# A change to a kernel

A Trainium2 kernel in raw Bass. Each change is traced through the code before it is run; then its result is given, and at the end why.

## The inputs

From the reference program:

~~~python
kernel_name = 'mk_audio_tower_d1_tok_audfeat1024_r4_538192'
~~~

The reference program's inputs, by name, type and shape:

~~~text
x: float32 [16, 128, 250]
L0_tok_w_emb: float32 [256, 128]
L0_tok_b_emb: float32 [256]
L0_tok_w1: float32 [512, 256]
L0_tok_b1: float32 [512]
L0_tok_w2: float32 [256, 512]
L0_tok_b2: float32 [256]
L0_tok_gamma: float32 [256]
L0_tok_beta: float32 [256]
L0_attn_W_dq: float32 [128, 256]
L0_attn_W_uq: float32 [256, 128]
L0_attn_W_dkv: float32 [128, 256]
L0_attn_W_uk: float32 [256, 128]
L0_attn_W_uv: float32 [256, 128]
L0_attn_W_o: float32 [256, 256]
L0_ffn_w1: float32 [1024, 256]
L0_ffn_b1: float32 [1024]
L0_ffn_w2: float32 [256, 1024]
L0_ffn_b2: float32 [256]
~~~

## The kernel

This version passes the check below. Parts that the changes do not touch are left out, as marked.

~~~python
from contextlib import ExitStack
import concourse.bass as bass
from concourse import mybir
F32 = mybir.dt.float32
BF16 = mybir.dt.bfloat16
I16 = mybir.dt.int16
ALU = mybir.AluOpType
ACT = mybir.ActivationFunctionType
AX = mybir.AxisListType
BATCHES, FEAT_IN, SEQ = 16, 128, 250
DIM, HIDDEN, FFN = 256, 512, 1024
HEADS = 16
HEAD_DIM = DIM // HEADS
LATENT = 128
P = 128
TILES = 2
TT = SEQ // TILES
COLS = 256
KC = DIM // P
HC = HIDDEN // P
FC = FFN // P
# ... lines 22 to 35 left out
BLOCK = 500
BLOCK_TILES = BLOCK // TT
BLOCKS = BATCHES * SEQ // BLOCK
SLOT = 32
# ... lines 40 to 54 left out
def build(nc, x, w_emb, w_emb_t, b_emb, b_emb_row, w1_t, b1, w2_t, b2, gamma, beta, w_dq, w_uq_t, w_dkv_t, w_uk, w_uv,
          w_o_t, f_w1_t, f_b1, f_w2_t, f_b2, out):
    with ExitStack() as whole:
        def keep(name, shape, dt=F32):
            return whole.enter_context(nc.sbuf_tensor(name, shape, dt))
        def sem(name):
            return whole.enter_context(nc.semaphore(name))
        h2 = keep("h2", [TT, BATCHES * TILES, DIM])
        n2_rows = keep("n2_rows", [P, BATCHES * TILES, DIM])
# ... lines 64 to 68 left out
        f_w2q = keep("f_w2q", [P, FC, DIM], BF16)
        f_b1_col = keep("f_b1_col", [P, FC])
        f_b2_row = keep("f_b2_row", [TT, DIM])
        w_range = keep("w_range", [P, 2])
        attention(nc, whole, sem, x, w_emb, w_emb_t, b_emb, b_emb_row, w1_t, b1, w2_t, b2, gamma, beta, w_dq, w_uq_t,
                  w_dkv_t, w_uk, w_uv, w_o_t, f_w1_t, f_b1, f_w2_t, f_b2,
                  h2, n2_rows, n2_absmax, ident, ident_bf, ones, f_w1q, f_w2q, f_b1_col, f_b2_row, w_range)
        feed_forward(nc, sem, h2, n2_rows, n2_absmax, ident, ident_bf, ones, f_w1q, f_w2q, f_b1_col, f_b2_row,
                     w_range, out)
def attention(nc, whole, sem, x, w_emb, w_emb_t, b_emb, b_emb_row, w1_t, b1, w2_t, b2, gamma, beta, w_dq, w_uq_t,
              w_dkv_t, w_uk, w_uv, w_o_t, f_w1_t, f_b1, f_w2_t, f_b2,
              h2, n2_rows, n2_absmax, ident, ident_bf, ones, f_w1q, f_w2q, f_b1_col, f_b2_row, w_range):
    with ExitStack() as ctx:
        def sb(name, shape, dt=F32):
            return ctx.enter_context(nc.sbuf_tensor(name, shape, dt))
# ... lines 84 to 132 left out
        half = BATCHES * TILES // 2
        quarter = half // 2
        raw_w1 = n2_rows[:, half:half + quarter, :].rearrange("p t d -> p (t d)")
        raw_w2 = n2_rows[:, half + quarter:, :].rearrange("p t d -> p (t d)")
        w_absmax = sb("w_absmax", [P, 2])
        w_inv = sb("w_inv", [P, 2])
        early = n2_rows
# ... lines 140 to 148 left out
        bias_rows = h2[0:PARTS, half:half + 2, :]
        bias_rest = [h2[0:PARTS, half + 2 + 2 * i:half + 4 + 2 * i, :] for i in range(2)]
        bias_part = [h2[0:PARTS, half + 6 + i, :].bitcast(BF16).rearrange("p (b n) -> p b n", b=2)
                     for i in range(PARTS)]
        bank_a = [ctx.enter_context(nc.psum_tensor(f"bank_a{i}", [P, 512], F32)) for i in range(2)]
        ps_s = ctx.enter_context(nc.psum_tensor("ps_s", [P, 3, 512], F32))
        ps_t = ctx.enter_context(nc.psum_tensor("ps_t", [P, 2, 512], F32))
        ps_y = ctx.enter_context(nc.psum_tensor("ps_y", [P, 512], F32))
        max_t_all = ps_t[:, 0, 384:512].bitcast(BF16).rearrange("p (t n) -> p t n", t=TILES)
        max_t_view = max_t_all[MAX_ROW:MAX_ROW + MAX_ROWS, :, :]
        hid_bank = [bank_a[1], bank_a[0]]
        qk_bank = [bank_a[1], bank_a[0]]
        row_bank = [bank_a[1], ps_y]
        logit_bank = bank_a[0]
        emb_bank = bank_a[1]
        norm_bank = bank_a[1]
        latent_bank = bank_a[0]
        value_bank = bank_a[1]
        b = [Batch(n) for n in range(BATCHES)]
        s_x = [sem(f"s_x{i}") for i in range(4)]
        s_w_hx = sem("s_w_hx")
        s_w_emb = sem("s_w_emb")
        s_b_hx = sem("s_b_hx")
        s_w_tok = sem("s_w_tok")
        s_w_att = sem("s_w_att")
        s_w_ffn = sem("s_w_ffn")
        s_bias = sem("s_bias")
        s_const = sem("s_const")
        s_pad = sem("s_pad")
        s_slots = sem("s_slots")
        s_hx_mm = sem("s_hx_mm")
        s_hx = sem("s_hx")
        s_pre_mm = sem("s_pre_mm")
        s_pre_ev = sem("s_pre_ev")
        s_wq = sem("s_wq")
        s_ints = sem("s_ints")
        s_wred = sem("s_wred")
        s_spread = sem("s_spread")
        s_spread_mm = sem("s_spread_mm")
        s_pick = sem("s_pick")
        s_parts = sem("s_parts")
        s_hid_mm = [sem(f"s_hid_mm{i}") for i in range(2)]
        s_hid = [sem(f"s_hid{i}") for i in range(2)]
        s_emb_tok = sem("s_emb_tok")
        s_logit_mm = sem("s_logit_mm")
        s_gate_neg = sem("s_gate_neg")
        s_gate_exp = sem("s_gate_exp")
        s_y_gated = sem("s_y_gated")
        s_bnw = [sem(f"s_bnw{i}") for i in range(3)]
        s_mvw = [sem(f"s_mvw{i}") for i in range(3)]
        s_eps2 = sem("s_eps2")
        s_var = [sem(f"s_var{i}") for i in range(3)]
# ... lines 201 to 212 left out
        s_rest = [sem(f"s_rest{i}") for i in range(2)]
        s_part2 = [sem(f"s_part2_{i}") for i in range(2)]
        s_part3 = [sem(f"s_part3_{i}") for i in range(2)]
        s_values = sem("s_values")
        s_stack = [sem(f"s_stack{i}") for i in range(STACKS)]
        s_score_mm = sem("s_score_mm")
        s_score_max = sem("s_score_max")
        s_neg_hi = sem("s_neg_hi")
        s_neg_max = sem("s_neg_max")
        s_max_t = sem("s_max_t")
        s_max_row = sem("s_max_row")
        s_max_rows = sem("s_max_rows")
        s_shift_mm = sem("s_shift_mm")
        s_exp = sem("s_exp")
        s_pv = sem("s_pv")
        s_yt = sem("s_yt")
        s_y_tok = [sem(f"s_y_tok{i}") for i in range(2)]
        s_recip = [sem(f"s_recip{i}") for i in range(2)]
        s_attn = [sem(f"s_attn{i}") for i in range(2)]
        s_h2 = sem("s_h2")
# ... lines 233 to 239 stand in the diff
        def _(sp):
            sp.dma_start(w_emb_rows[:, :, :], w_emb.rearrange("(c p) l -> p c l", p=P)).then_inc(s_w_hx, 16)
            sp.dma_start(x_sb[:, 0:1, :], x[0:1].rearrange("b l t -> l b t")).then_inc(s_x[0], 16)
            sp.dma_start(b_emb_col[:, :], b_emb).then_inc(s_b_hx, 16)
            sp.dma_start(b1_col[:, :], b1).then_inc(s_b_hx, 16)
            for i, src in enumerate((b_emb_row, b2)):
                sp.dma_start(bias_rows[:, i, :], src.rearrange("(a n) -> a n", a=1).broadcast_to([PARTS, DIM]))\
                    .then_inc(s_bias, 16)
            sp.dma_start(w2_sb[:, :, :], w2_t.rearrange("(c p) n -> p c n", p=P)).then_inc(s_w_tok, 16)
            for row, src in ((gamma_row, gamma), (beta_row, beta)):
                sp.dma_start(row[:, :], src.rearrange("(a n) -> a n", a=1).broadcast_to([TT, DIM]))\
                    .then_inc(s_w_tok, 16)
            sp.dma_start(w_uv_sb, w_uv.rearrange("(c p) n -> p c n", p=P)).then_inc(s_w_att, 16)
            sp.dma_start(w_o_sb, w_o_t.rearrange("(c p) n -> p c n", p=P)).then_inc(s_w_att, 16)
            sp.dma_start(w_dkv_sb[:, :, :], w_dkv_t.rearrange("(c p) n -> p c n", p=P)).then_inc(s_w_att, 16)
            for n, (lo, hi) in enumerate(((1, 4), (4, 10), (10, BATCHES))):
                sp.dma_start(x_sb[:, lo:hi, :], x[lo:hi].rearrange("b l t -> l b t")).then_inc(s_x[n + 1], 16)
            sp.dma_start(raw_w1, f_w1_t.rearrange("(c p) n -> p c n", p=P)).then_inc(s_w_ffn, 16)
            sp.dma_start(raw_w2, f_w2_t.rearrange("(c p) n -> p c n", p=P)).then_inc(s_w_ffn, 16)
            sp.dma_start(f_b1_col[:, :], f_b1).then_inc(s_w_ffn, 16)
            sp.dma_start(f_b2_row[:, :], f_b2.rearrange("(a n) -> a n", a=1).broadcast_to([TT, DIM]))\
                .then_inc(s_w_ffn, 16)
            def stacked(b, side, part, there):
                wait(sp, s_shift_mm, (b.n - STACKS + 1) * HEADS)
                wait(sp, there[side], b.n + 1)
                for t in range(TERMS):
                    if (Q_PART, K_PART)[side][t] == part:
                        stack = (q_stack, k_stack)[side][b.third]
                        sp.dma_start(stack[t * HEAD_DIM:(t + 1) * HEAD_DIM, :, :],
                                     parts[:, side, part, :, :]).then_inc(s_stack[b.third], 16)
            def fill():
# ... lines 271 to 274 left out
                stacked(b[0], 0, 2, s_part3)
                stacked(b[0], 1, 2, s_part3)
# ... lines 277 to 280 left out
                stacked(b[1], 0, 2, s_part3)
                stacked(b[1], 1, 2, s_part3)
# ... lines 283 to 285 left out
                stacked(b[2], 1, 2, s_part3)
                stacked(b[2], 0, 2, s_part3)
# ... lines 288 to 290 left out
                stacked(b[3], 0, 2, s_part3)
                stacked(b[3], 1, 0, s_part1)
                stacked(b[3], 1, 1, s_part2)
                stacked(b[3], 1, 2, s_part3)
                stacked(b[4], 0, 0, s_part1)
                stacked(b[4], 0, 1, s_part2)
                stacked(b[4], 0, 2, s_part3)
                stacked(b[4], 1, 0, s_part1)
                stacked(b[4], 1, 1, s_part2)
                stacked(b[4], 1, 2, s_part3)
            def step(p0, p1, p2, p3, p4):
                stacked(p0, 0, 0, s_part1)
                stacked(p0, 0, 1, s_part2)
                stacked(p0, 0, 2, s_part3)
                stacked(p0, 1, 0, s_part1)
                stacked(p0, 1, 1, s_part2)
                stacked(p0, 1, 2, s_part3)
            def drain():
# ... lines 309 to 311 left out
                stacked(b[15], 0, 2, s_part3)
                stacked(b[15], 1, 1, s_part2)
                stacked(b[15], 1, 2, s_part3)
            schedule(fill, step, range(5, 15), drain)
        @block.gpsimd
        def _(pool):
# ... lines 318 to 334 left out
            for m in (ident, ident_bf):
                pool.affine_select(out=m[:, :], in_=m[:, :], compare_op=ALU.not_equal, fill=1.0, base=0,
                                   pattern=[[-1, P]], channel_multiplier=1).then_inc(s_const, 1)
            pool.affine_select(out=causal[:, :], in_=causal[:, :], compare_op=ALU.is_ge, fill=MASKED, base=TT,
                               pattern=[[-1, SEQ]], channel_multiplier=1).then_inc(s_const, 1)
            pool.affine_select(out=diagonal[:, :, :], in_=diagonal[:, :, :], compare_op=ALU.is_ge, fill=MASKED,
                               base=0, pattern=[[0, 2], [1, TT]], channel_multiplier=-1).then_inc(s_const, 1)
            pool.wait_ge(s_const, N_CONST)
            for i in range(2):
                pool.memset(values[i][:, :, :, HEAD_DIM + 1:SLOT], 0.0).then_inc(s_slots, 1)
                pool.memset(values[i][:, :, :, HEAD_DIM:HEAD_DIM + 1], 1.0).then_inc(s_slots, 1)
            pool.wait_ge(s_slots, 4)
            def inverse_root(b, which):
                wait(pool, s_var[which], b.n + 1)
                if which < 2:
                    wait(pool, (s_h1, s_n1)[which], 2 * b.n)
                else:
                    wait(pool, s_n2, 2 * b.n)
                pool.tensor_tensor(rstd[:, which, :], var_eps[:, which, :], minus_half[:, :], ALU.pow)\
                    .then_inc(s_rstd[which], 1)
                if which > 0:
                    wait(pool, s_rstd[which], b.n + 1)
                    pool.tensor_tensor(shift[:, which, :], neg_mean[:, which, :], rstd[:, which, :], ALU.mult)\
                        .then_inc(s_shift[which], 1)
            def third_part(b, side):
                wait(pool, s_part2[side], b.n + 1)
                pool.tensor_tensor(parts[:, side, 2, :, 0:SEQ], rest[:, side, :, :],
                                   parts[:, side, 1, :, 0:SEQ], ALU.subtract).then_inc(s_part3[side], 1)
            def fill():
                inverse_root(b[0], 0)
                inverse_root(b[0], 1)
                inverse_root(b[1], 0)
                third_part(b[0], 1)
                third_part(b[0], 0)
                inverse_root(b[1], 1)
                inverse_root(b[2], 0)
                third_part(b[1], 1)
                third_part(b[1], 0)
                inverse_root(b[2], 1)
                third_part(b[2], 1)
                inverse_root(b[3], 0)
                third_part(b[2], 0)
                inverse_root(b[3], 1)
                inverse_root(b[0], 2)
                third_part(b[3], 0)
                third_part(b[3], 1)
            def step(p0, p1, p2, p3, p4):
                inverse_root(p1, 0)
                inverse_root(p1, 1)
                inverse_root(p4, 2)
                third_part(p1, 0)
                third_part(p1, 1)
            def drain():
                inverse_root(b[14], 0)
                inverse_root(b[14], 1)
                inverse_root(b[11], 2)
                third_part(b[14], 0)
                inverse_root(b[15], 0)
                third_part(b[14], 1)
                inverse_root(b[15], 1)
                third_part(b[15], 0)
                third_part(b[15], 1)
                inverse_root(b[12], 2)
                inverse_root(b[13], 2)
                inverse_root(b[14], 2)
# ... lines 400 to 402 left out
        def _(act):
# ... lines 404 to 408 left out
            def rounded_weights(n):
                if n == 0:
                    act.wait_ge(s_const, N_CONST)
                    act.wait_ge(s_wq, 3)
                raw = (raw_w1, raw_w2)[n]
                act.activation(raw, raw, ACT.Identity, bias=round_col[:, :],
                               scale=w_inv[:, n:n + 1]).then_inc(s_wq, 1)
            def integer_weights(n):
                raw, ints = ((raw_w1, f_w1q), (raw_w2, f_w2q))[n]
                act.wait_ge(s_wq, 4 + n)
                act.activation(ints[:, :, :], raw.rearrange("p (c n) -> p c n", c=ints.shape[1]),
                               ACT.Identity, bias=minus_round[:, :]).then_inc(s_ints, 1)
            def hidden(b, pair):
                if is_first(b):
                    act.wait_ge(s_hx, N_HX)
# ... lines 424 to 447 left out
                act.activation(n1_t[:, :, :], norm_bank[:, 0:KC * SEQ], ACT.Copy).then_inc(s_n1t, 1)
            def latent(b):
                wait(act, s_c_mm, b.n + 1)
                wait(act, s_v_mm, b.n)
                wait(act, s_qk_mm[1], b.n)
                act.activation(c_t[:, :], latent_bank[:, 0:SEQ], ACT.Copy).then_inc(s_c, 1)
            def first_part(b, side):
                wait(act, s_qk_mm[side], b.n + 1)
                wait(act, s_stack[(b.n - 1) % STACKS], 16 * STACK_DMAS * ((b.n - 1) // STACKS + 1))
                act.activation(parts[:, side, 0, :, 0:SEQ], qk_bank[side][:, 0:KC * SEQ], ACT.Copy)\
                    .then_inc(s_part1[side], 1)
            def second_part(b, side):
                wait(act, s_rest[side], b.n + 1)
                act.activation(parts[:, side, 1, :, 0:SEQ], rest[:, side, :, :], ACT.Copy)\
                    .then_inc(s_part2[side], 1)
            def norm1(b):
                wait(act, s_n1t_mm, b.n)
                wait(act, s_shift[1], b.n + 1)
                for t in range(TILES):
                    act.activation(n1[:, t, :], h2[:, 2 * b.n + t, :], ACT.Identity,
                                   bias=shift[:, 1, t:t + 1], scale=rstd[:, 1, t:t + 1]).then_inc(s_n1, 1)
            def norm2(b):
                if b.n == BATCHES // 2:
                    act.wait_ge(s_ints, 2)
                wait(act, s_shift[2], b.n + 1)
                for t in range(TILES):
                    act.activation(n2_rows[0:TT, 2 * b.n + t, :], h2[:, 2 * b.n + t, :],
                                   ACT.Identity, bias=shift[:, 2, t:t + 1], scale=rstd[:, 2, t:t + 1])\
                        .then_inc(s_n2, 1)
            def value_rows(b):
                if is_first(b):
                    act.wait_ge(s_slots, 4)
                wait(act, s_v_mm, b.n + 1)
                wait(act, s_pv, (b.n - 1) * GROUPS)
                for t in range(TILES):
                    act.activation(values[b.parity][:, t, :, 0:HEAD_DIM], value_bank[0:TT, t * DIM:(t + 1) * DIM],
                                   ACT.Copy).then_inc(s_values, 1)
            def attended(b, pair):
                wait(act, s_pv, b.n * GROUPS + 2 * pair + 2)
                for t in range(TILES):
                    wait(act, s_y_tok[t], b.n)
                act.activation(y_t[:, 2 * pair:2 * pair + 2, :], ps_y[:, 0:2 * SEQ], ACT.Copy)\
                    .then_inc(s_yt, 1)
            def fill():
                hidden(b[0], 0)
                hidden(b[0], 1)
                gate(b[0])
# ... lines 495 to 633 left out
                exponentials(b[14], 0, 2)
                attended(b[13], 1)
                exponentials(b[14], 2, 10)
                attended(b[14], 0)
                exponentials(b[14], 12, 1)
                norm2(b[12])
                exponentials(b[14], 13, 3)
                exponentials(b[15], 0, 1)
                value_rows(b[15])
                exponentials(b[15], 1, 2)
                attended(b[14], 1)
                exponentials(b[15], 3, 5)
                norm2(b[13])
                exponentials(b[15], 8, 6)
                attended(b[15], 0)
                exponentials(b[15], 14, 2)
                attended(b[15], 1)
                norm2(b[14])
                norm2(b[15])
            schedule(fill, step, range(5, 15), drain)
# ... lines 654 to 659 stand in the diff
            dve.memset(parts[:, :, :, :, SEQ:COLS], 0.0).then_inc(s_pad, 1)
            def bias_split():
                dve.wait_ge(s_bias, 16 * N_BIAS)
                rest = bias_rows
                for i in range(PARTS):
                    dve.tensor_copy(bias_part[i][:, :, :], rest[:, :, :]).then_inc(s_parts, 1)
                    dve.wait_ge(s_parts, 2 * i + 1)
                    if i + 1 < PARTS:
                        dve.tensor_tensor(bias_rest[i][:, :, :], rest[:, :, :], bias_part[i][:, :, :], ALU.subtract)\
                            .then_inc(s_parts, 1)
                        dve.wait_ge(s_parts, 2 * i + 2)
                        rest = bias_rest[i]
                done = 2 * PARTS - 1
                dve.wait_ge(s_const, N_CONST)
                dve.tensor_scalar(bias_parts[0:PARTS, :, :], bias_part[0][:, :, :], ident[0:PARTS, 0:1], None, ALU.mult)\
                    .then_inc(s_parts, 1)
                for i in range(1, PARTS):
                    dve.wait_ge(s_parts, done + i)
                    dve.scalar_tensor_tensor(out=bias_parts[0:PARTS, :, :], in0=bias_part[i][:, :, :],
                                             scalar=ident[0:PARTS, i:i + 1], in1=bias_parts[0:PARTS, :, :],
# ... lines 680 to 699 left out
            def latent_product():
                dve.wait_ge(s_pre_mm, 1)
                dve.tensor_copy(a_t, ps_s[:, 1, 0:KC * DIM].rearrange("p (c n) -> p c n", c=KC))\
                    .then_inc(s_pre_ev, 1)
            def query_weights():
                dve.wait_ge(s_pre_mm, 1)
                for k in range(KC):
                    view = ps_s[:, 0, k * DIM:(k + 1) * DIM].rearrange("p (j c r) -> p c r j", c=KC, r=HEAD_DIM)
                    for c in range(KC):
                        dve.tensor_copy(w_q[:, k, c, :, :], view[:, c, :, :]).then_inc(s_pre_ev, 1)
            def value_weights():
                dve.wait_ge(s_pre_mm, 1)
                dve.tensor_copy(v_eff[:, :], ps_t[:, 1, 0:DIM]).then_inc(s_pre_ev, 1)
            def key_weights():
                dve.wait_ge(s_pre_mm, 2)
                view = ps_t[:, 0, 0:DIM].rearrange("p (j c r) -> p c r j", c=KC, r=HEAD_DIM)
                for c in range(KC):
                    dve.tensor_copy(k_eff_t[:, c, :, :], view[:, c, :, :]).then_inc(s_pre_ev, 1)
# ... lines 718 to 726 left out
            def weight_scales():
                dve.wait_ge(s_spread_mm, 1)
                dve.tensor_reduce(w_range[:, :], ps_s[:, 1, 0:2 * P].rearrange("p (c n) -> p c n", c=2), AX.X,
                                  ALU.max).then_inc(s_wq, 1)
                dve.wait_ge(s_wq, 1)
                dve.tensor_scalar(w_range[:, :], w_range[:, :], MIN_RANGE, 1.0 / QUANT_MAX, ALU.max, ALU.mult)\
                    .then_inc(s_wq, 1)
                dve.wait_ge(s_wq, 2)
                dve.reciprocal(w_inv[:, :], w_range[:, :]).then_inc(s_wq, 1)
# ... lines 736 to 787 left out
            def split(b, side):
                src = qk_bank[side][:, 0:KC * SEQ].rearrange("p (c n) -> p c n", c=KC)
                wait(dve, s_part1[side], b.n + 1)
                wait(dve, s_part3[side], b.n)
# ... lines 792 to 848 left out
            def norm2_range(b):
                wait(dve, s_n2, 2 * b.n + 2)
                dve.tensor_reduce(n2_absmax[0:TT, b.n:b.n + 1], n2_rows[0:TT, 2 * b.n:2 * b.n + TILES, :], AX.XY,
# ... lines 852 to 1033 left out
        def _(pe):
            def embedding_product(i):
                pe.wait_ge(s_w_hx, 16 * 2)
                for c in range(KC):
                    mm = pe.matmul(ps_s[:, i, 0:DIM], w_emb_rows[:, c, :],
                                   w1_sb[:, c, i * DIM:(i + 1) * DIM], start=(c == 0), stop=(c == KC - 1))
                mm.then_inc(s_hx_mm, 1)
            def embedding_bias():
                pe.wait_ge(s_b_hx, 16 * 2)
                for h in range(HC):
                    for c in range(KC):
                        mm = pe.matmul(ps_s[:, 2, h:h + 1], w1_sb[:, c, h * P:(h + 1) * P], b_emb_col[:, c:c + 1],
                                       start=(c == 0), stop=(c == KC - 1))
                mm.then_inc(s_hx_mm, 1)
            def merged_weights():
                pe.wait_ge(s_w_att, 16 * N_ATT)
                for c in range(KC):
                    mm = pe.matmul(ps_s[:, 0, c * DIM:(c + 1) * DIM], w_dq_sb[:, c * P:(c + 1) * P], w_uq_sb,
                                   start=True, stop=True)
                for c in range(KC):
                    mm = pe.matmul(ps_s[:, 1, c * DIM:(c + 1) * DIM], w_uq_sb[:, c * P:(c + 1) * P], w_dq_sb,
                                   start=True, stop=True)
                for c in range(KC):
                    mm = pe.matmul(ps_t[:, 1, 0:DIM], w_uv_sb[:, c, :], w_o_sb[:, c, :], start=(c == 0),
                                   stop=(c == KC - 1))
                mm.then_inc(s_pre_mm, 1)
            def merged_keys():
                pe.wait_ge(s_pre_ev, 1)
                for c in range(KC):
                    mm = pe.matmul(ps_t[:, 0, 0:DIM], w_uk_sb[:, c, :], a_t[:, c, :], start=(c == 0),
                                   stop=(c == KC - 1))
                mm.then_inc(s_pre_mm, 1)
# ... lines 1066 to 1069 left out
            def hidden(b, pair):
# ... lines 1071 to 1075 left out
                for k in range(2):
                    h = 2 * pair + k
                    mm = pe.matmul(hid_bank[pair][:, k * SEQ:(k + 1) * SEQ], w_hx[:, h * P:(h + 1) * P],
                                   x_sb[:, b.n, :], start=True, stop=True)
                mm.then_inc(s_hid_mm[pair], 1)
# ... lines 1081 to 1084 left out
            def embedding_rows(b):
                if is_first(b):
                    pe.wait_ge(s_w_emb, 16)
                    pe.wait_ge(s_parts, N_PARTS)
                    pe.wait_ge(s_pad, N_PAD)
                bias(emb_bank[0:TT, :], 0)
                for t in range(TILES):
                    mm = pe.matmul(emb_bank[0:TT, t * DIM:(t + 1) * DIM], x_sb[:, b.n, t * TT:(t + 1) * TT],
                                   w_emb_sb[:, :], start=False, stop=True, skip_group_check=True)
                mm.then_inc(s_emb_tok, 1)
            def logit(b, t):
                if is_first(b):
                    pe.wait_ge(s_w_tok, 16 * N_TOK)
                    pe.wait_ge(s_parts, N_PARTS)
                    pe.wait_ge(s_pad, N_PAD)
# ... lines 1100 to 1103 left out
                for c in range(HC):
                    mm = pe.matmul(logit_bank[0:TT, t * DIM:(t + 1) * DIM], hid_t[:, c, t * TT:(t + 1) * TT],
                                   w2_sb[:, c, :], start=False, stop=(c == HC - 1), skip_group_check=True)
                mm.then_inc(s_logit_mm, 1)
            def norm_t(b):
                wait(pe, s_n1, 2 * b.n + 2)
                for t in range(TILES):
                    for k in range(KC):
                        mm = pe.transpose(norm_bank[:, k * SEQ + t * TT:k * SEQ + (t + 1) * TT],
                                          n1[:, t, k * P:(k + 1) * P], ident[0:TT, 0:TT])
                mm.then_inc(s_n1t_mm, 1)
            def latent(b):
                wait(pe, s_n1t, b.n + 1)
                for k in range(KC):
                    mm = pe.matmul(latent_bank[:, 0:SEQ], w_dkv_sb[:, k, :], n1_t[:, k, :], start=(k == 0),
                                   stop=(k == KC - 1))
                mm.then_inc(s_c_mm, 1)
            def queries(b):
                if is_first(b):
                    pe.wait_ge(s_pre_ev, 5)
                wait(pe, s_n1t, b.n + 1)
                for o in range(KC):
                    for k in range(KC):
                        mm = pe.matmul(qk_bank[0][:, o * SEQ:(o + 1) * SEQ],
                                       w_q[:, k, o, :, :].rearrange("p r j -> p (r j)"), n1_t[:, k, :],
                                       start=(k == 0), stop=(k == KC - 1))
                mm.then_inc(s_qk_mm[0], 1)
            def keys(b):
                if is_first(b):
                    pe.wait_ge(s_pre_ev, 8)
                wait(pe, s_c, b.n + 1)
                for o in range(KC):
                    mm = pe.matmul(qk_bank[1][:, o * SEQ:(o + 1) * SEQ],
                                   k_eff_t[:, o, :, :].rearrange("p r j -> p (r j)"), c_t[:, :],
                                   start=True, stop=True)
                mm.then_inc(s_qk_mm[1], 1)
            def value_rows(b):
                if is_first(b):
                    pe.wait_ge(s_pre_ev, 6)
                wait(pe, s_c, b.n + 1)
                for t in range(TILES):
                    mm = pe.matmul(value_bank[0:TT, t * DIM:(t + 1) * DIM], c_t[:, t * TT:(t + 1) * TT],
                                   v_eff[:, :], start=True, stop=True)
                mm.then_inc(s_v_mm, 1)
            def scores(b, g):
# ... lines 1149 to 1151 left out
                for j in range(GH):
# ... lines 1153 to 1155 left out
                    mm = pe.matmul(ps_s[0:TT, 1 + j // 2, j % 2 * SEQ:(j % 2 + 1) * SEQ], q[:, TT:SEQ],
                                   k[:, 0:SEQ], start=True, stop=True)
                mm.then_inc(s_score_mm, 1)
            def maxima_t(b, pair):
                wait(pe, s_neg_max, 2 * b.n + pair + 1)
                for t in range(TILES):
                    mm = pe.transpose(max_t_all[:, t, 0:TT], neg_max[:, pair, t, :], ident_bf[0:TT, 0:TT])
                mm.then_inc(s_max_t, 1)
# ... lines 1164 to 1177 left out
            def attend(b, g):
# ... lines 1179 to 1181 left out
                for t in range(TILES):
                    for j in range(GH):
                        h = GH * g + j
                        p = probs[g % 2][:, 1:3, j, :] if t == 0 else probs[g % 2][:, 0:1, j, :]
                        mm = pe.matmul(ps_y[SLOT * j:SLOT * (j + 1), col + t * TT:col + SEQ],
                                       values[b.parity][:, t, h, :], p,
                                       start=(t == 0), stop=(t == TILES - 1), skip_group_check=True)
                mm.then_inc(s_pv, 1)
            def attended_rows(b, t):
                wait(pe, s_yt, 2 * b.n + 2)
                for g in range(GROUPS):
                    mm = pe.transpose(row_bank[t][0:TT, g * P:(g + 1) * P], y_t[:, g, t * TT:(t + 1) * TT],
                                      ident[:, :])
                mm.then_inc(s_y_tok[t], 1)
            def fill():
# ... lines 1197 to 1224 left out
                pe.wait_ge(s_pre_ev, 6)
# ... lines 1226 to 1239 left out
                pe.wait_ge(s_wq, 1)
# ... lines 1241 to 1250 left out
                pe.wait_ge(s_pre_ev, 8)
# ... lines 1252 to 1261 left out
                pe.wait_ge(s_pre_ev, 6)
# ... lines 1263 to 1542 left out
                shifted(b[15], 12, 4)
                pe.wait_ge(s_yt, 31)
                attend(b[15], 2)
                attend(b[15], 3)
                pe.wait_ge(s_attn[0], 15)
                attended_rows(b[15], 0)
                pe.wait_ge(s_yt, 32)
                attended_rows(b[15], 1)
            schedule(fill, step, range(5, 15), drain)
SUPER = 2 * BLOCK
SUPERS = BATCHES * SEQ // SUPER
PAIRS = 3
PIECES = 4
FIRST = 2
def feed_forward(nc, sem, h2, n2_rows, n2_absmax, ident, ident_bf, ones, f_w1q, f_w2q, f_b1_col, f_b2_row,
                 w_range, out):
    with ExitStack() as ctx:
        def sb(name, shape, dt=F32):
            return ctx.enter_context(nc.sbuf_tensor(name, shape, dt))
        gelu = sb("gelu", [P, FC, BATCHES * SEQ])
        flat = n2_rows[:, :, :].rearrange("p t d -> p (t d)")
# ... lines 1564 to 1575 stand in the diff
        g_words = FC * BLOCK // 2
        gi = [flat[:, i * g_words:(i + 1) * g_words].bitcast(I16).rearrange("p (c n) -> p c n", c=FC)
              for i in range(2)]
        gq = [flat[:, (2 + i) * g_words:(3 + i) * g_words].bitcast(BF16).rearrange("p (c n) -> p c n", c=FC)
              for i in range(2)]
        columns = sb("columns", [P, 11])
        n2_range, n2_all, n2_scale, n2_inv, scale1, g_range, \
            g_all, g_scale, g_inv, scale2, first_gelu = (columns[:, i:i + 1] for i in range(11))
        bias1 = sb("bias1", [P, FC])
        g_absmax = sb("g_absmax", [P, SUPERS * FC])
        ps_n = [ctx.enter_context(nc.psum_tensor(f"ps_n{i}", [P, KC * BLOCK_TILES, P], BF16)) for i in range(2)]
        ps_h = ctx.enter_context(nc.psum_tensor("ps_h", [P, 2 * PAIRS, 512], F32))
        ps_o = ps_h
        f_range = sem("f_range")
        f_spread = sem("f_spread")
        f_table = sem("f_table")
        f_all = sem("f_all")
        f_scale = sem("f_scale")
        f_first = sem("f_first")
        f_rounded = sem("f_rounded")
# ... lines 1596 to 1601 stand in the diff
        f_zero = sem("f_zero")
        g_range_s = sem("g_range_s")
        g_spread = sem("g_spread")
        g_all_s = sem("g_all_s")
        g_resid = sem("g_resid")
        g_scale_s = sem("g_scale_s")
        g_first_act = sem("g_first_act")
        g_first_dve = sem("g_first_dve")
        g_ints_act = sem("g_ints_act")
        g_ints_dve = sem("g_ints_dve")
        g_q = sem("g_q")
        g_mm = sem("g_mm")
        g_res = sem("g_res")
        g_store = sem("g_store")
        def on_dve(m, k):
            return k == 1 and m % 3 == 0
        def made_before(m, k, dve):
            return sum(1 for i in range(2, 2 * m + k + 1) if on_dve(i // 2, i % 2) == dve)
        def piece(k):
            return slice(k * FC // PIECES, (k + 1) * FC // PIECES)
        def converted(m, k):
            return PIECES + 2 * (m - 1) + k + 1 if m else PIECES // 2 * (k + 1)
        def half(k):
            return slice(k * FC // 2, (k + 1) * FC // 2)
        def wait_ints(eng, m, k):
            eng.wait_ge(g_ints_dve if on_dve(m, k) else g_ints_act, made_before(m, k, on_dve(m, k)))
# ... lines 1628 to 1633 stand in the diff
                sp.dma_start(rows[m], h2[:, 2 * m:2 * m + 2, :]).then_inc(g_store, 16)
            sp.wait_ge(g_store, 16 * 2 * BLOCKS)
        @block.gpsimd
        def _(pool):
            pool.wait_ge(f_scale, 2)
            for m in range(FIRST, BLOCKS):
                pool.wait_ge(f_first, 2 * FIRST - 1) if m == FIRST else pool.wait_ge(f_ints, m - FIRST)
                pool.tensor_scalar(integers_at(m, 0), rows_of(m), n2_inv[0:TT, 0:1], 1.0, ALU.mult, ALU.mult)\
                    .then_inc(f_rounded, 1)
                pool.wait_ge(f_rounded, m - FIRST + 1)
                pool.tensor_copy(integers_at(m, 1), integers_at(m, 0)).then_inc(f_ints, 1)
            pool.wait_ge(g_scale_s, 4)
            pool.wait_ge(g_q, converted(1, 0))
            for n in range(2 * BLOCKS):
                rows = h2[:, 2 * n:2 * n + 2, :]
                pool.tensor_tensor(rows, rows, b2_scaled.rearrange("p (t n) -> p t n", t=1)
                                   .broadcast_to([TT, 2, DIM]), ALU.add).then_inc(g_resid, 1)
        @block.scalar
        def _(act):
            act.activation(first_gelu[:, :], ones[:, 0:1], ACT.Gelu).then_inc(f_table, 1)
            act.wait_ge(f_scale, 4)
            for s in range(SUPERS):
                if s == SUPERS - 1:
                    act.wait_ge(f_nt, 1)
                for h in range(FC):
                    n = s * FC + h
                    act.wait_ge(f_h_mm, n + 1)
# ... lines 1661 to 1668 left out
            for m in range(1, BLOCKS):
                for k in range(2):
                    if not on_dve(m, k):
                        if m >= 2:
                            act.wait_ge(g_q, converted(m - 2, k))
                        act.activation(gi[m % 2][:, half(k), :], gelu[:, half(k), m * BLOCK:(m + 1) * BLOCK],
                                       ACT.Copy, scale=g_inv[:, 0:1]).then_inc(g_ints_act, 1)
        @block.vector
        def _(dve):
            dve.memset(g_absmax[:, :], 0.0).then_inc(f_zero, 1)
            dve.tensor_reduce(n2_range[:, :], n2_absmax[:, :], AX.X, ALU.max).then_inc(f_range, 1)
            dve.wait_ge(f_range, 1)
            dve.tensor_scalar(spread[0], ident[:, :], n2_range[:, 0:1], None, ALU.mult).then_inc(f_spread, 1)
            dve.wait_ge(f_all, 1)
            dve.tensor_reduce(n2_all[:, :], ps_h[:, 2 * PAIRS - 1, 0:P], AX.X, ALU.max).then_inc(f_range, 1)
            dve.wait_ge(f_range, 2)
            dve.tensor_scalar(n2_scale[:, :], n2_all[:, :], MIN_RANGE, 1.0 / QUANT_MAX, ALU.max, ALU.mult)\
                .then_inc(f_scale, 1)
            dve.wait_ge(f_scale, 1)
            dve.reciprocal(n2_inv[:, :], n2_scale[:, :]).then_inc(f_scale, 1)
            dve.tensor_tensor(scale1[:, :], n2_scale[:, :], w_range[:, 0:1], ALU.mult).then_inc(f_scale, 1)
            dve.wait_ge(f_scale, 3)
            dve.tensor_scalar(bias1[:, :], f_b1_col[:, :], scale1[:, 0:1], None, ALU.mult).then_inc(f_scale, 1)
            def first_integers():
                dve.wait_ge(f_scale, 2)
                for m in range(FIRST):
                    dve.tensor_scalar(integers_at(m, 0), rows_of(m), n2_inv[0:TT, 0:1], None, ALU.mult)\
                        .then_inc(f_first, 1)
                    dve.wait_ge(f_first, 2 * m + 1)
# ... lines 1698 to 1705 stand in the diff
                dve.wait_ge(f_gelu, n + count)
                dve.tensor_reduce(g_absmax[:, n:n + 1], gelu[:, h:h + count, s * SUPER:(s + 1) * SUPER], AX.XY,
                                  ALU.max, apply_absolute_value=True).then_inc(f_gmax, 1)
            first_integers()
            dve.wait_ge(f_zero, 1)
            turned(0)
            turned(1)
            for s in range(SUPERS):
                for h in range(0, FC, 2):
                    if s == SUPERS - 1 and h == FC - 2:
                        ranges(s, h, 1)
# ... lines 1717 to 1724 stand in the diff
            dve.tensor_scalar(spread[1], ident[:, :], g_range[:, 0:1], None, ALU.mult).then_inc(g_spread, 1)
            dve.wait_ge(g_all_s, 1)
            dve.tensor_reduce(g_all[:, :], ps_h[:, 2 * PAIRS - 1, 0:P], AX.X, ALU.max).then_inc(g_range_s, 1)
            dve.wait_ge(g_range_s, 2)
            dve.tensor_scalar(g_scale[:, :], g_all[:, :], MIN_RANGE, 1.0 / QUANT_MAX, ALU.max, ALU.mult)\
                .then_inc(g_scale_s, 1)
            dve.wait_ge(g_scale_s, 1)
            dve.reciprocal(g_inv[:, :], g_scale[:, :]).then_inc(g_scale_s, 1)
            dve.tensor_tensor(scale2[:, :], g_scale[:, :], w_range[:, 1:2], ALU.mult).then_inc(g_scale_s, 1)
            dve.wait_ge(g_scale_s, 3)
            dve.tensor_scalar(b2_scaled, f_b2_row[:, :], scale2[0:TT, 0:1], None, ALU.mult)\
                .then_inc(g_scale_s, 1)
            def first_pieces():
                for k in range(PIECES):
                    if k % 2 == 0:
                        dve.tensor_scalar(gi[0][:, piece(k), :], gelu[:, piece(k), 0:BLOCK], g_inv[:, 0:1], None,
                                          ALU.mult).then_inc(g_first_dve, 1)
                        dve.wait_ge(g_first_dve, k // 2 + 1)
                    else:
                        dve.wait_ge(g_first_act, k // 2 + 1)
                    dve.tensor_copy(gq[0][:, piece(k), :], gi[0][:, piece(k), :]).then_inc(g_q, 1)
            def second_integers(m, k):
                if on_dve(m, k):
                    if m >= 2:
                        dve.wait_ge(g_q, converted(m - 2, k))
                    dve.tensor_scalar(gi[m % 2][:, half(k), :], gelu[:, half(k), m * BLOCK:(m + 1) * BLOCK],
                                      g_inv[:, 0:1], None, ALU.mult).then_inc(g_ints_dve, 1)
                wait_ints(dve, m, k)
                if m >= 2:
                    dve.wait_ge(g_mm, 2 * (m - 2) + 2)
                dve.tensor_copy(gq[m % 2][:, half(k), :], gi[m % 2][:, half(k), :]).then_inc(g_q, 1)
            def results(m, k):
                n = 2 * m + k
                dve.wait_ge(g_mm, n + 1)
                dve.wait_ge(g_resid, n + 1)
                rows = h2[:, 2 * n:2 * n + 2, :].rearrange("p t n -> p (t n)")
                dve.scalar_tensor_tensor(out=rows, in0=ps_o[0:TT, n % (2 * PAIRS), :], scalar=scale2[0:TT, 0:1],
                                         in1=rows, op0=ALU.mult, op1=ALU.add).then_inc(g_res, 1)
            first_pieces()
            for m in range(1, BLOCKS + 1):
                for k in range(2):
                    if m < BLOCKS:
                        second_integers(m, k)
                    results(m - 1, k)
# ... lines 1769 to 1780 stand in the diff
            def first_layer(s, h):
                n = s * FC + h
                pair = n % PAIRS
# ... lines 1784 to 1793 stand in the diff
            pe.matmul(ps_h[:, 2 * PAIRS - 1, 0:P], ones[:, :], spread[0], start=True, stop=True)\
                .then_inc(f_all, 1)
            transposed(0)
            transposed(1)
# ... lines 1798 to 1805 stand in the diff
            def second_layer(m, k, chunks):
                bank = 2 * m + k // 2
                to = ps_o[0:TT, bank % (2 * PAIRS), k % 2 * DIM:(k % 2 + 1) * DIM]
                for h in chunks:
                    mm = pe.matmul(to, gq[m % 2][:, h, k * TT:(k + 1) * TT], f_w2q[:, h, :],
                                   start=(h == 0 and k % 2 == 0), stop=(h == FC - 1), skip_group_check=True)
                if k % 2 and h == FC - 1:
                    mm.then_inc(g_mm, 1)
            pe.wait_ge(f_gelu, SUPERS * FC)
            for i in range(PIECES):
                pe.wait_ge(g_q, i + 1)
                for k in range(BLOCK_TILES):
                    second_layer(0, k, range(i * FC // PIECES, (i + 1) * FC // PIECES))
            for m in range(1, BLOCKS):
                for k in range(BLOCK_TILES):
                    bank = 2 * m + k // 2
                    if k % 2 == 0 and bank >= 2 * PAIRS:
                        pe.wait_ge(g_res, bank - 2 * PAIRS + 1)
                    if k == 0:
                        pe.wait_ge(g_q, converted(m, 0))
                    second_layer(m, k, range(0, FC // 2))
                    if k == 0:
                        pe.wait_ge(g_q, converted(m, 1))
                    second_layer(m, k, range(FC // 2, FC))
_INS = [("x", "x", "plain"), ("w_emb", "L0_tok_w_emb", "plain"), ("w_emb_t", "L0_tok_w_emb", "turned"),
        ("b_emb", "L0_tok_b_emb", "column"), ("b_emb_row", "L0_tok_b_emb", "plain"),
        ("w1_t", "L0_tok_w1", "turned"), ("b1", "L0_tok_b1", "column"), ("w2_t", "L0_tok_w2", "turned"),
        ("b2", "L0_tok_b2", "plain"), ("gamma", "L0_tok_gamma", "plain"), ("beta", "L0_tok_beta", "plain"),
        ("w_dq", "L0_attn_W_dq", "plain"), ("w_uq_t", "L0_attn_W_uq", "turned"),
        ("w_dkv_t", "L0_attn_W_dkv", "turned"), ("w_uk", "L0_attn_W_uk", "plain"),
        ("w_uv", "L0_attn_W_uv", "plain"), ("w_o_t", "L0_attn_W_o", "turned"), ("f_w1_t", "L0_ffn_w1", "turned"),
        ("f_b1", "L0_ffn_b1", "column"), ("f_w2_t", "L0_ffn_w2", "turned"), ("f_b2", "L0_ffn_b2", "plain")]
# ... lines 1838 to 1854 left out
~~~

## The check

Each version is built for the chip and then run in the instruction-level simulator with its race detector on. The run must end, and the outputs must be finite and agree with the reference within bounds. A version can fail by a data race, a semaphore race, a deadlock, NaN or inf, wrong values, a read of memory that it has not written, or a refusal by the build. The simulator fills memory that was never written with NaN and refuses most reads of bytes that still belong to an earlier tile.

## Change 1, to the kernel above

~~~diff
--- before.py
+++ after.py
@@ -233,7 +233,7 @@
         s_n2 = sem("s_n2")
         s_absmax = sem("s_absmax")
         N_TOK, N_ATT, N_FFN, N_BIAS = 3, 6, 4, 2
-        N_CONST, N_PAD, N_PARTS, N_HX = 15, 5, 8, 3
+        N_CONST, N_PAD, N_PARTS, N_HX = 15, 6, 8, 3
         STACK_DMAS = 2 * TERMS
         block = ctx.enter_context(nc.Block())
         @block.sync
@@ -654,6 +654,7 @@
         @block.vector
         def _(dve):
             dve.memset(n2_absmax[:, :], 0.0).then_inc(s_pad, 1)
+            dve.memset(n2_rows[96:P, quarter - 2:quarter, :], 0.0).then_inc(s_pad, 1)
             dve.memset(bias_ones[:, :], 1.0).then_inc(s_pad, 1)
             dve.memset(bias_parts[:, :, :], 0.0).then_inc(s_pad, 1)
             dve.memset(neg_max[:, :, :, :], 0.0).then_inc(s_pad, 1)
@@ -1564,12 +1565,12 @@
         region = BLOCK_TILES * DIM
         words = region // 2
         tail = gelu[:, FC - 1, BATCHES * SEQ - region:BATCHES * SEQ]
-        def rows_of(m):
-            return flat[0:TT, m * region:(m + 1) * region]
-        def integers_at(m, bf):
-            where = tail[0:TT, :] if m == 0 else rows_of(m - 1)
+        def rows_of(m, count=TT):
+            return flat[0:count, m * region:(m + 1) * region]
+        def integers_at(m, bf, count=TT):
+            where = tail[0:count, :] if m == 0 else rows_of(m - 1, count)
             return where[:, bf * words:(bf + 1) * words].bitcast(BF16 if bf else I16)
-        x_t = [sb(f"x_t{i}", [P, 2, KC * BLOCK_TILES, P], BF16) for i in range(2)]
+        x_t = [sb(f"x_t{i}", [P, 2, BLOCK_TILES * KC, P], BF16) for i in range(2)]
         words_t = [t[:, :, :, :].rearrange("p b c n -> p (b c n)").bitcast(F32) for t in x_t]
         spread = [gelu[:, 0, 0:P], words_t[0][:, 0:P]]
         b2_scaled = words_t[1][0:TT, 0:DIM]
@@ -1596,6 +1597,7 @@
         f_ints = sem("f_ints")
         f_nt = sem("f_nt")
         f_xq = sem("f_xq")
+        f_xd = sem("f_xd")
         f_h_mm = sem("f_h_mm")
         f_gelu = sem("f_gelu")
         f_gmax = sem("f_gmax")
@@ -1628,6 +1630,11 @@
         block = ctx.enter_context(nc.Block())
         @block.sync
         def _(sp):
+            for m in range(FIRST, BLOCKS):
+                sp.wait_ge(f_ints, m - FIRST + 1)
+                if m >= 4:
+                    sp.wait_ge(f_h_mm, (m // 2 - 1) * FC)
+                sp.dma_start_transpose(x_t[m // 2 % 2][:, m % 2, :, :], integers_at(m, 1, P)).then_inc(f_xd, 16)
             rows = out.rearrange("b t d -> (b t) d").rearrange("(m k p) d -> m p k d", k=2, p=TT)
             for m in range(2 * BLOCKS):
                 sp.wait_ge(g_res, m + 1)
@@ -1698,8 +1705,6 @@
                     dve.tensor_copy(integers_at(m, 1), integers_at(m, 0)).then_inc(f_first, 1)
             def turned(m):
                 dve.wait_ge(f_nt, m + 1)
-                if m >= 4:
-                    dve.wait_ge(f_h_mm, (m // 2 - 1) * FC)
                 dve.tensor_copy(x_t[m // 2 % 2][:, m % 2, :, 0:TT + 1], ps_n[m % 2][:, :, 0:TT + 1]).then_inc(f_xq, 1)
             def ranges(s, h, count):
                 n = s * FC + h
@@ -1717,8 +1722,6 @@
                         ranges(s, h + 1, 1)
                     else:
                         ranges(s, h, 2)
-                    if s + 1 < SUPERS and h in (0, 2):
-                        turned(2 * (s + 1) + h // 2)
             dve.wait_ge(f_gmax, SUPERS * FC // 2 + 1)
             dve.tensor_reduce(g_range[:, :], g_absmax[:, :], AX.X, ALU.max).then_inc(g_range_s, 1)
             dve.wait_ge(g_range_s, 1)
@@ -1769,12 +1772,10 @@
         @block.tensor
         def _(pe):
             def transposed(m):
-                pe.wait_ge(f_first, 2 * m + 2) if m < FIRST else pe.wait_ge(f_ints, m - FIRST + 1)
-                if m >= 2:
-                    pe.wait_ge(f_xq, m - 1)
+                pe.wait_ge(f_first, 2 * m + 2)
                 for c in range(KC):
                     for k in range(BLOCK_TILES):
-                        mm = pe.transpose(ps_n[m % 2][:, c * BLOCK_TILES + k, 0:TT],
+                        mm = pe.transpose(ps_n[m % 2][:, k * KC + c, 0:TT],
                                           integers_at(m, 1)[:, k * DIM + c * P:k * DIM + (c + 1) * P],
                                           ident_bf[0:TT, 0:TT])
                 mm.then_inc(f_nt, 1)
@@ -1784,10 +1785,10 @@
                 if n >= PAIRS:
                     pe.wait_ge(f_gelu, n - PAIRS + 1)
                 for b in range(2):
-                    pe.wait_ge(f_xq, 2 * s + b + 1)
+                    pe.wait_ge(f_xq, b + 1) if s == 0 else pe.wait_ge(f_xd, 16 * (2 * s + b + 1 - FIRST))
                     for c in range(KC):
                         mm = pe.matmul(ps_h[:, 2 * pair + b, 0:BLOCK], f_w1q[:, c, h * P:(h + 1) * P],
-                                       x_t[s % 2][:, b, c * BLOCK_TILES:(c + 1) * BLOCK_TILES, 0:TT],
+                                       x_t[s % 2][:, b, :, :].rearrange("p (k c) n -> p k c n", c=KC)[:, :, c, 0:TT],
                                        start=(c == 0), stop=(c == KC - 1))
                 mm.then_inc(f_h_mm, 1)
             pe.wait_ge(f_spread, 1)
@@ -1798,8 +1799,6 @@
             for s in range(SUPERS):
                 for h in range(FC):
                     first_layer(s, h)
-                    if s + 1 < SUPERS and h in (0, 2):
-                        transposed(2 * (s + 1) + h // 2)
             pe.wait_ge(g_spread, 1)
             pe.matmul(ps_h[:, 2 * PAIRS - 1, 0:P], ones[:, :], spread[1], start=True, stop=True)\
                 .then_inc(g_all_s, 1)
~~~

### Trace

1. Hunks in order.
 - `N_PAD` goes from 5 to 6.
 - DVE gains a memset of `n2_rows[96:P, quarter - 2:quarter, :]`, incrementing `s_pad`.
 - `rows_of` and `integers_at` gain a partition count. `x_t` swaps the factors of its third size.
 - New semaphore `f_xd`.
 - The SP queue gains a loop over m = 2..7: a wait on `f_ints`, for m >= 4 a wait on `f_h_mm`, then `dma_start_transpose` into `x_t`, incrementing `f_xd` by 16.
 - DVE `turned` loses its `f_h_mm` wait and its calls for m >= 2.
 - PE `transposed` loses its `f_ints` and `f_xq` waits and its calls for m >= 2, and fills `ps_n` at `k * KC + c`.
 - `first_layer` waits on `f_xq` for s = 0 and on `f_xd` for later s, and reads `x_t` as (k c).

2. Sizes. `TT` is 125, `BLOCK` is 500, `BLOCK_TILES` is 4 and `BLOCKS` is 8. `region` is 4*256 = 1024 words and `words` is 512. `integers_at(m, 1, P)` for m >= 2 is `rows_of(m - 1, 128)`, columns 512..1023 in fp32, bitcast to [128, 1024] bf16. `x_t` stays at 2*8*128 bf16 per partition, so space does not grow.

3. Is the layout right? Input column k*256 + c*128 + p is block k*2 + c, element p. A blockwise transpose gives `x_t[p, b, k*2+c, n]`. The PE path writes `k * KC + c` for m = 0 and 1, and the matmul takes `"p (k c) n -> p k c n"` at `[:, :, c, 0:TT]`, which is [128, 4, 125] = 500 columns in k, n order. All three agree.

4. Is the DMA transpose legal? The Trainium skill's DMA page asks for HWDGE, an SBUF destination, a 2-byte dtype, a partition dim that is a multiple of 16, and 32-byte alignment. SP issues it, the dtype is bf16, and there are 128 partitions; that explains the `count=P` argument. The source offset is (m-1)*4096 + 2048 bytes into the row, a multiple of 32 relative to the tensor. The destination slices step by 2048 bytes. The bases are not printed. All the transposes come from SP, so no second transposing stream exists in the printed code. How the builder treats a 3-D destination is not shown; nothing printed refuses it.

5. Who wrote partitions 125..127 of the sources? The bf16 halves lie in `n2_rows` tiles 4(m-1)+2 and 4(m-1)+3: m=2 reads tiles 6, 7; m=3 reads 10, 11; m=4 reads 14, 15; m=5 reads 18, 19; m=6 reads 22, 23; m=7 reads 26, 27. `half` is 16 and `quarter` is 8. Tiles 16..31 hold `raw_w1` and `raw_w2` on all 128 partitions, which closes m = 5, 6 and 7. The new memset covers tiles 6 and 7 from partition 96, so for m=2 they have been written. Tiles 10, 11, 14 and 15 depend on `early = n2_rows` and its left-out lines; that point stays open, though memsetting only 6..7 fits early weights that fill 8..15.

6. Can stray bits in those rows matter? They land in columns 125..127 of `x_t`, and the matmul reads `0:TT`. `spread[1]` and `b2_scaled` are views of `x_t`, but DVE writes those bytes before they are read. The contents are harmless.

7. The memset and its neighbours. It starts at partition 96 and covers 32 partitions, a whole quadrant. `s_pad` gets six DVE increments against `N_PAD` 6. PE waits for `N_PAD` in `embedding_rows`, well before `norm2(b[3])` writes tiles 6 and 7 on ACT, so that pair is ordered through the chain.

8. Source ordering. Pool's `tensor_copy` increments `f_ints`; for m=2 the count is 1, and SP waits for m - 2 + 1 = 1. For m=7 SP waits for 6, the last. Pool's next step m+1 writes `rows_of(m)`, not `rows_of(m-1)`, so a transpose in flight is not overwritten by Pool. Later `gi` and `gq` overwrite the rows, but only after the whole first layer, whose s=3 waits take all six transposes.

9. Destination ordering. m = 2, 3 write `x_t[1]`, which has no earlier user. m = 4, 5 write `x_t[0]` and wait for `f_h_mm` >= 8, the end of s=0. m = 6, 7 write `x_t[1]` and wait for 16, the end of s=1. This replaces the wait removed from `turned`.

10. Removed blocks. `f_nt` now reaches 2; `act.wait_ge(f_nt, 1)` is still met, and `turned(1)` waits for 2. `f_xq` reaches 2, and PE waits for at most 2 at s=0. In `transposed`, m=1 uses `ps_n[1]`, so no reuse remains. SP's stores start after the last transpose is issued and depend on `g_res`; the transposes depend on Pool and PE, not on the stores. No cycle appears.

11. The `f_xd` counts. PE at s=1 waits for 16*(2+0+1-2) = 16, then 32. At s=2 it waits for 48 and 64, at s=3 for 80 and 96. The totals match six DMAs of 16. Can 16 be reached by something other than m=2's sixteen increments?

12. Follow SP. It issues m=2, then waits `f_ints` >= 2 and issues m=3. `f_ints` comes from Pool, which never waits on `f_xd`. So nothing requires m=2 to be complete before m=3 starts posting to the same `f_xd`. The DMA page of the Trainium skill says completion is not FIFO per issuing engine, and that two in-flight DMAs sharing one semaphore can satisfy an intermediate wait before the earlier one has landed. Increments of m=3 can therefore meet PE's wait for 16, and PE then reads `x_t[1][:, 0]` with part of m=2 still unwritten.

13. Does the extra wait for m=4 help? `f_h_mm` >= 8 shows that s=0 is finished, and s=0 waits on `f_xq`, not on `f_xd`. So m=2, 3 and 4 may all be outstanding, and even the 32 wait can be met by m=4's increments. m=6 waits `f_h_mm` >= 16, which implies that PE has seen 32, but not that m=4 precedes m=5. The 48 and 80 waits have the same flaw.

14. Could Pool's pace separate them? Pool runs two operations over 1024 elements between transposes, so in time m=2 probably lands first. That is timing, not an ordering edge. Other DMA uses visible here either wait for a full group (`16 * N_ATT`, `16 * 2`) or split semaphores: the four `x` loads on the same SP queue use `s_x[0..3]`. No printed DMA wait takes a partial count of concurrent DMAs on one semaphore; `f_xd` does.

15. Weighing. Layout, buffer reuse, totals and the removed waits close. The unseen early layout and the builder's view of the 3-D transpose remain smaller risks. The strongest finding is the shared `f_xd`: `f_xd >= 16` can be met by different increments, with no edge between DMA m=2 and m=3. The values would probably be right on the simulated schedule, so the race detector should be what objects. The forecast is a semaphore race.

Verdict before the run: it fails with a semaphore race (chance of passing: 25 in 100).

### Result

The version produced NaN or inf.

~~~text
NonfiniteError: n2_rows has 7 nan elements, 0.005340576171875%
~~~

## Trying a fix

The percentage gives 7 / 131072 elements: one whole [128, 1024] bf16 source, `integers_at(m, 1, P)`. The added transpose reads 128 partitions, but Pool writes only 125. Partitions 125..127 keep older bits; unwritten rows would hold far more NaN. Their 3*512 fp32 words, likely early weights, have low halves whose exponent bits are all ones about once in 256: about 6 NaN. Raw weights in tiles 16..31 carry the same danger, so step 6 fails. Zeros are needed after the last fp32 use and before each transpose. A Pool memset from partition 96, just before each bf16 copy, serves all six blocks whatever the early layout. Steps 11 to 13 name a second slip, shared `f_xd`; SP must see each transpose complete before issuing the next.

~~~diff
--- before.py
+++ after.py
@@ -1633,4 +1633,6 @@
             for m in range(FIRST, BLOCKS):
                 sp.wait_ge(f_ints, m - FIRST + 1)
+                if m > FIRST:
+                    sp.wait_ge(f_xd, 16 * (m - FIRST))
                 if m >= 4:
                     sp.wait_ge(f_h_mm, (m // 2 - 1) * FC)
@@ -1648,5 +1650,6 @@
                 pool.tensor_scalar(integers_at(m, 0), rows_of(m), n2_inv[0:TT, 0:1], 1.0, ALU.mult, ALU.mult)\
                     .then_inc(f_rounded, 1)
-                pool.wait_ge(f_rounded, m - FIRST + 1)
+                pool.memset(integers_at(m, 1, P)[96:P, :], 0.0).then_inc(f_rounded, 1)
+                pool.wait_ge(f_rounded, 2 * (m - FIRST + 1))
                 pool.tensor_copy(integers_at(m, 1), integers_at(m, 0)).then_inc(f_ints, 1)
             pool.wait_ge(g_scale_s, 4)
~~~

The memset touches only the dead bf16 half of `rows_of(m - 1)`; the doubled `f_rounded` wait orders it before the copy over partitions 96..124. Every source row is then finite. SP now issues one transpose at a time, so later `f_xd` increments follow those PE counts, and SP's new waits need only its own DMAs. Remaining risks are the left-out users of `n2_rows` and the simulator's treatment of the 3-D transpose destination. Chance of passing: 80 in 100.

The patched version failed with a data race.

~~~text
RaceCondition: Serialization hazard (Pool instruction with Q7 core 6 writing SBUF partitions 96-111 then Pool instruction with Q7 core 0 writing SBUF partitions 96-111): the earlier instruction is Pool instruction #137 and engine Pool is only synchronized with Pool instructions through #136 when the current instruction issues; two Q7 cores both reading, or both writing, the same 16 SBUF partitions at the same time can corrupt data and hang the Pool engine (seen on trn2 hardware). Make the Pool engine wait for the earlier instruction's completion before it issues the current one.
Earlier instruction:
[cut]
~~~

### A second try, on top of the first

The NaN check no longer fires before this stop; a hazard that the first patch introduced does. Pool cores are counted from an operand's start partition. The memset starts at 96, so core 0 serves 96..111; the `tensor_scalar` starts at 0, so core 6 serves them. The order is `tensor_scalar`, memset, then one wait for both. The message has Pool synchronized through #136 but not #137, which matches the `tensor_scalar` just before the memset, though the instruction text is cut. Disjoint bytes do not help: the rule concerns partitions. A wait must stand between the two. Since `f_rounded` gains two a turn, its count after that `tensor_scalar` is `2 * (m - FIRST) + 1`. The memset-to-copy and copy-to-next-turn borders already have waits.

~~~diff
--- before.py
+++ after.py
@@ -1650,4 +1650,5 @@
                 pool.tensor_scalar(integers_at(m, 0), rows_of(m), n2_inv[0:TT, 0:1], 1.0, ALU.mult, ALU.mult)\
                     .then_inc(f_rounded, 1)
+                pool.wait_ge(f_rounded, 2 * (m - FIRST) + 1)
                 pool.memset(integers_at(m, 1, P)[96:P, :], 0.0).then_inc(f_rounded, 1)
                 pool.wait_ge(f_rounded, 2 * (m - FIRST + 1))
~~~

Each turn now runs `tensor_scalar`, wait 2(m-2)+1, memset, wait 2(m-2)+2, copy, and the next turn waits on `f_ints`. Every pair of Pool instructions with different core mappings is separated, and each count is reached by earlier Pool work, so no deadlock follows. What remains is whatever the stop hid: the transposes after this point, their placement in `x_t`, and the reuse of those buffers. Chance of passing: 84 in 100.

The patched version passed the check.

The passing run confirms finite transpose sources, the order between Pool's `tensor_scalar` and memset, and the layout; it was not run on a chip. The zeroing makes the NaN operands finite; the printed code uses those bytes in no result, so that hunk satisfies the check and changes no output. The `f_xd` wait closes the gap of steps 11 to 13 but orders more than needed: it gives up overlap between transposes, where a semaphore per transpose would keep it. No run tested that hunk alone. The memset of tiles 6 and 7 is now redundant. "Likely early weights" guesses at left-out lines. "Raw weights in tiles 16..31" is not exact: `rounded_weights` has by then rewritten those tiles in place, still as fp32, so the danger stays.

## Why change 1 failed

The rule for the NaN follows from the message and the code together: a non-finite element in a DMA transpose's source stops the run, here although no result uses it. Before the change, PE's `transposed` read `integers_at(m, 1)` on rows `0:TT` only, so the padding partitions never entered an operand. No result depends on the zeros: the bytes land in columns 125..127 and the matmul reads `0:TT`. By the code only the checker objects to this fault.

Two more rules bear on the patched version. For a shared count such as `f_xd`, an increment that a wait did not count is safe if it is ordered after the wait or after the increments that were counted; SP's wait supplies the second. For Pool, the second run's message asks for a wait between instructions whose differently numbered Q7 cores both read, or both write, the same 16 partitions. That hazard is real on trn2, and the kernel met it only through the first try's memset.

The trace in hindsight. Step 5 asked only whether somebody had written partitions 125..127, and let "Tiles 16..31 hold `raw_w1` and `raw_w2` on all 128 partitions" close m = 5, 6 and 7. For tiles 10, 11, 14 and 15 it left the point open, but on the same question: "early weights that fill 8..15" would not have made them safe, and step 15 called that a smaller risk. Written fp32 need not be finite bf16: `.bitcast(BF16 if bf else I16)` reads the low half of an fp32 word as a bf16 value of its own, whose exponent bits can be all ones. Step 6, "The contents are harmless", was right for the output but ignored that a NaN on the way also fails. The printed bitcast, the `0:TT` Pool writes and the fp32 `raw_w1` and `raw_w2` would have raised the question for m = 5..7 without the left-out early layout.

The fault of steps 12 and 13, `f_xd` shared by DMAs in flight, stands on the DMA page and would be real on a chip. No run reported it: the first stopped at the NaN, and both patched versions already had SP's wait. Step 15 ranked it first although the NaN operand is met on any schedule.

To carry over. When a DMA transpose is widened to padding partitions, trace what those partitions last held and read it in the operand's dtype: leftover fp32 seen as bf16 can be NaN to a checker that tests operands, even where later code skips those columns.
